# A change to a kernel

A Trainium2 kernel in raw Bass. Each change is traced through the code before it is run; then its result is given, and at the end why.

## The inputs

From the reference program:

~~~python
kernel_name = 'mk_pixart_seq_d2_seqx_r8_b7dfe6'
~~~

The reference program's inputs, by name, type and shape:

~~~text
x: float32 [16, 128, 128]
ctx_1024: float32 [16, 128, 128]
cond_1024: float32 [16, 128]
L0_xcond_Wq: float32 [128, 128]
L0_xcond_bq: float32 [128]
L0_xcond_Wkv: float32 [128, 256]
L0_xcond_bkv: float32 [256]
L0_xcond_Wp: float32 [128, 128]
L0_xcond_bp: float32 [128]
L0_xcond_Wss_q: float32 [128, 256]
L0_xcond_bss_q: float32 [256]
L0_xcond_Wss_kv: float32 [128, 256]
L0_xcond_bss_kv: float32 [256]
L1_xcond_W_mod: float32 [128, 768]
L1_xcond_b_mod: float32 [768]
L1_xcond_W_qkv: float32 [128, 384]
L1_xcond_b_qkv: float32 [384]
L1_xcond_W_proj: float32 [128, 128]
L1_xcond_b_proj: float32 [128]
L1_xcond_W_qc: float32 [128, 128]
L1_xcond_b_qc: float32 [128]
L1_xcond_W_kvc: float32 [128, 256]
L1_xcond_b_kvc: float32 [256]
L1_xcond_W_cproj: float32 [128, 128]
L1_xcond_b_cproj: float32 [128]
L1_xcond_W_mlp1: float32 [128, 512]
L1_xcond_b_mlp1: float32 [512]
L1_xcond_W_mlp2: float32 [512, 128]
L1_xcond_b_mlp2: float32 [128]
~~~

## The kernel

This version passes the check below. Parts that the changes do not touch are left out, as marked.

~~~python
from contextlib import ExitStack
import concourse.bass as bass
from concourse import mybir
F32 = mybir.dt.float32
BF16 = mybir.dt.bfloat16
U32 = mybir.dt.uint32
ALU = mybir.AluOpType
ACT = mybir.ActivationFunctionType
AX = mybir.AxisListType
CROSS0, SELF1, CROSS1 = range(3)
LAYERS = 3
EPS = (1e-5, 1e-6, 1e-6, 1e-6)
B, T, H = 16, 128, 128
HEADS = 16
D = H // HEADS
PAIRS = HEADS // 2
HALF = 64
MLP = 4
UNITS = LAYERS * B
PER = 4
GROUPS = UNITS // PER
MLP_GROUPS = B // PER
TOK = PER * T
CHUNK = HEADS // 2
CP = CHUNK // 2
Q_PART = (0, 0, 0, 1, 1, 2)
K_PART = (0, 1, 2, 0, 1, 0)
TERMS = len(Q_PART)
SROWS = TERMS * D
MROWS = SROWS + 2
STACKS = 3
MOVES = 2 * TERMS
MISC = 3
R_Q, R_K, R_V = (0, 3, 6), (1, 4, 7), (2, 5, 8)
R_SSQ, R_SSKV, R_MOD, R_MLP1, ROWS = 9, 11, 13, 19, 23
M_SCALE = (0, 5, None, 7)
M_SHIFT = (1, 4, None, 6)
M_KV_SCALE, M_KV_SHIFT = 2, 3
def build(nc, x, ctx_1024, cond_1024, L0_xcond_Wq, L0_xcond_bq, L0_xcond_Wkv, L0_xcond_bkv,
# ... lines 40 to 47 left out
    def row(v):
        return v.rearrange("(r n) -> r n", n=H)
    with ExitStack() as stack:
        def sb(name, shape, dt=F32):
            return stack.enter_context(nc.sbuf_tensor(name, shape, dt))
        def sem(name):
            return stack.enter_context(nc.semaphore(name))
        score_ps = stack.enter_context(nc.psum_tensor("score_ps", [128, 2, 512], F32))
        keyed_ps = stack.enter_context(nc.psum_tensor("keyed_ps", [128, 2, 512], F32))
        attn_ps = stack.enter_context(nc.psum_tensor("attn_ps", [128, 512], F32))
        misc_ps = stack.enter_context(nc.psum_tensor("misc_ps", [128, MISC, 512], F32))
        xs = sb("xs", [T, B, H])
# ... lines 60 to 64 left out
        w1, w2 = sb("w1", [H, MLP * H]), sb("w2", [H, MLP, H])
        w_qk = sb("w_qk", [H, LAYERS, 2, H])
        brow, brow_p = sb("brow", [ROWS, H]), sb("brow_p", [ROWS, H])
        bcol, bcol_p = sb("bcol", [H, ROWS]), sb("bcol_p", [H, ROWS])
        b_out = sb("b_out", [128, 4, H])
        b_gate = sb("b_gate", [128, 2, H])
        c_raw, c_exp, c_sig = sb("c_raw", [B, H]), sb("c_exp", [B, H]), sb("c_sig", [B, H])
        c_silu = sb("c_silu", [B, H])
        c_col, c_rep = sb("c_col", [H, B]), sb("c_rep", [H, B, 128])
        mod = sb("mod", [H, 8, B])
        gate = sb("gate", [128, B, 2, H])
        ident, ident_b = sb("ident", [128, 128]), sb("ident_b", [128, 128], BF16)
# ... lines 77 to 83 left out
        rest = sb("rest", [128, 2, TOK])
        stack_q = sb("stack_q", [128, STACKS, PAIRS, TOK], BF16)
        stack_k = sb("stack_k", [128, STACKS, PAIRS, TOK], BF16)
        values = sb("values", [T, STACKS, PER, HEADS, D + 1])
        neg_max = sb("neg_max", [T, 2, 2, PAIRS])
        max_parts = sb("max_parts", [T, 2, 2, 2, PAIRS], BF16)
        max_rows = sb("max_rows", [2 * HEADS, 2, T], BF16)
        probs = sb("probs", [T, 3, CHUNK * T])
        r_sum = sb("r_sum", [T, 2, HEADS])
        attn = sb("attn", [T, 2, H])
        attn_t = sb("attn_t", [H, 2, T])
        x_bias = sb("x_bias", [T, 2, H])
        branch = sb("branch", [T, 2, H])
        mlp_in = sb("mlp_in", [H, B, T])
        hidden = sb("hidden", [H, 2, MLP, 4 * T])
        mlp_out = sb("mlp_out", [T, 2, 4, H])
        loaded = {n: sem("loaded_" + n) for n in (
            "cond", "brow", "wss", "wmod", "wA", "wB", "wC", "w1", "w2", "bout")}
        x_in = [sem(f"x_in{i}") for i in range(4)]
        c_in = [sem(f"c_in{i}") for i in range(4)]
        consts_ready, stack_ones, values_ones = sem("consts_ready"), sem("stack_ones"), sem("values_ones")
# ... lines 105 to 110 left out
        qk_ps, hi_ready, rest_ready, split_ready = sem("qk_ps"), sem("hi_ready"), sem("rest_ready"), sem("split_ready")
# ... lines 112 to 115 left out
            sem("score_done"), sem("max_done"), sem("max_split"), sem("max_ps"), sem("max_row_ready"))
        max_landed = [sem(f"max_landed{i}") for i in range(4)]
        keyed_done, probs_ready, attn_done = sem("keyed_done"), sem("probs_ready"), sem("attn_done")
        sum_inv, attn_ready, attn_t_ps, attn_t_ready = (
            sem("sum_inv"), sem("attn_ready"), sem("attn_t_ps"), sem("attn_t_ready"))
        proj_ps, branch_added, x_bias_ready, gated = (
            sem("proj_ps"), sem("branch_added"), sem("x_bias_ready"), sem("gated"))
        hidden_ps, hidden_ready, mlp_ps, mlp_biased, mlp_gated = (
            sem("hidden_ps"), sem("hidden_ready"), sem("mlp_ps"), sem("mlp_biased"), sem("mlp_gated"))
        x_final, stored = sem("x_final"), sem("stored")
        block = stack.enter_context(nc.Block())
        FIRST, LAST = -10, UNITS + 5
        def unit(u):
            return 0 <= u < UNITS
        def front_at(tick, step):
            g, left = divmod(tick - step + 10, PER)
            return g if left == 0 and 0 <= g < GROUPS + MLP_GROUPS and (g < GROUPS or step < 2) else None
        def layer(g):
            return g // (B // PER)
        def batches(g):
            b = PER * (g % (B // PER))
            return b, b + PER
        NORMS = [(g, n) for g in range(GROUPS + MLP_GROUPS) for n in range(2)
                 if n == 0 or layer(g) in (CROSS0, CROSS1)]
        def norms_to(g, n):
            return NORMS.index((g, n)) + 1
        def stat_steps_to(g, n):
            return sum(1 if (layer(a), m) == (CROSS1, 1) else 2 * PER + 1 for a, m in NORMS[:norms_to(g, n)])
        def at_tick(tick):
            g1, g2, g3 = (front_at(tick, i) for i in (1, 2, 3))
            return ([("norm", g1, 0)] * (g1 is not None)
                    + [("norm", g2, 1)] * (g2 is not None and (g2, 1) in NORMS)
                    + [("k", g3)] * (g3 is not None) + [("gate", tick)] * (0 <= tick < B)
                    + [("q", g2)] * (g2 is not None) + [("v", g3)] * (g3 is not None)
                    + [("attn", tick - 1)] * unit(tick - 1) + [("max", tick + 2)] * unit(tick + 2)
                    + [("proj", tick - 1)] * unit(tick - 1))
        MISC_ORDER = [("bias",), ("mod",)] + [use for tick in range(FIRST, LAST) for use in at_tick(tick)]
        read_by = {"bias": lambda: (bias_cols, 3), "mod": lambda: (mod_ready, 2),
                   "norm": lambda g, n: (normed_t_ready, norms_to(g, n)),
                   "q": lambda g: (rest_ready, 2 * g + 1), "k": lambda g: (rest_ready, 2 * g + 2),
                   "v": lambda g: (v_ready, g + 1), "gate": lambda b: (gate_ready, b + 1),
                   "attn": lambda u: (attn_t_ready, u + 1), "max": lambda u: (max_row_ready, u + 1),
                   "proj": lambda u: (branch_added, u + 1)}
        def misc(*use):
            return misc_ps[:, MISC_ORDER.index(use) % MISC, :]
        def q_in_place(eng, g):
            eng.wait_ge(q_landed[g % STACKS], 16 * MOVES * (g // STACKS + 1))
        def k_in_place(eng, g):
            eng.wait_ge(k_landed[g % STACKS], 16 * MOVES * (g // STACKS + 1))
        def max_rows_landed(eng, u):
            eng.wait_ge(max_landed[u % 4], 32 * (u // 4 + 1))
        @block.sync
        def _(sp):
            for i in range(4):
                sp.dma_start(xs[:, 4 * i:4 * i + 4, :], x_d[:, 4 * i:4 * i + 4, :]).then_inc(x_in[i], 16)
                sp.dma_start(cs[:, 4 * i:4 * i + 4, :], ctx_d[:, 4 * i:4 * i + 4, :]).then_inc(c_in[i], 16)
                if i == 0:
                    sp.dma_start(wq0[:, :], L0_xcond_Wq).then_inc(loaded["wA"], 16)
                    sp.dma_start(wkv0[:, :], L0_xcond_Wkv).then_inc(loaded["wA"], 16)
                    sp.dma_start(wp0[:, :], L0_xcond_Wp).then_inc(loaded["wA"], 16)
            sp.dma_start(wqkv[:, :], L1_xcond_W_qkv).then_inc(loaded["wB"], 16)
            sp.dma_start(wproj[:, :], L1_xcond_W_proj).then_inc(loaded["wB"], 16)
            sp.dma_start(wqc[:, :], L1_xcond_W_qc).then_inc(loaded["wC"], 16)
            sp.dma_start(wkvc[:, :], L1_xcond_W_kvc).then_inc(loaded["wC"], 16)
            sp.dma_start(wcproj[:, :], L1_xcond_W_cproj).then_inc(loaded["wC"], 16)
            sp.dma_start(w1[:, :], L1_xcond_W_mlp1).then_inc(loaded["w1"], 16)
            sp.dma_start(w2[:, :, :], L1_xcond_W_mlp2.rearrange("(c p) n -> p c n", p=H)).then_inc(loaded["w2"], 16)
            def move_parts(g, n, parity):
                if parity == 0:
                    sp.wait_ge(hi_ready, 2 * g + n + 1)
                    sp.wait_ge(split_ready, 2 * (2 * g + n + 1))
                    if n == 1:
                        sp.wait_ge(stack_ones, min(g, STACKS - 1) + 1)
                    if g >= STACKS:
                        sp.wait_ge(keyed_done, 2 * PER * (g - STACKS + 1))
                at = HALF * parity
                dst, part, landed = ((stack_q, Q_PART, q_landed), (stack_k, K_PART, k_landed))[n]
                for t in range(TERMS):
                    sp.dma_start(dst[at + D * t:at + D * (t + 1), g % STACKS, :, :],
                                 parts[at:at + HALF, n, part[t], :]).then_inc(landed[g % STACKS], 16)
            def move_max(u):
                sp.wait_ge(max_row_ready, u + 1)
                if u >= PER * STACKS:
                    sp.wait_ge(keyed_done, 2 * (u - PER * STACKS) + 2)
                j = u % PER
                for e in range(2):
                    sp.dma_start(stack_q[HALF * e + SROWS:HALF * e + MROWS, u // PER % STACKS, :, T * j:T * (j + 1)],
                                 max_rows[2 * PAIRS * e:2 * PAIRS * (e + 1), u % 2, :]).then_inc(max_landed[u % 4], 16)
            for tick in range(FIRST, LAST):
                if unit(tick + 2):
                    move_max(tick + 2)
                for step in (3, 4, 5, 6):
                    if front_at(tick, step) is not None:
                        move_parts(front_at(tick, step), (step - 3) // 2, (step - 3) % 2)
            for q in range(4):
                sp.wait_ge(x_final, q + 1)
                sp.dma_start(out_d[:, 4 * q:4 * q + 4, :], xs[:, 4 * q:4 * q + 4, :]).then_inc(stored, 16)
            sp.wait_ge(stored, 16 * 4)
        @block.tensor
        def _(pe):
            misc_taken = [0]
            def take_misc(*use):
                n = misc_taken[0]
                assert MISC_ORDER[n] == use
                if n >= MISC:
                    kind, *which = MISC_ORDER[n - MISC]
                    pe.wait_ge(*read_by[kind](*which))
                misc_taken[0] += 1
                return misc(*use)
            def setup():
                pe.wait_ge(consts_ready, 4)
                pe.wait_ge(loaded["brow"], 16 * 9)
                pe.wait_ge(rows_permuted, 1)
                ps = take_misc("bias")
                pe.transpose(ps[:, 0:ROWS], brow[:, :], ident[0:ROWS, 0:ROWS])
                pe.transpose(ps[:, 32:32 + ROWS], brow_p[:, :], ident[0:ROWS, 0:ROWS])
                pe.wait_ge(cond_step, 3)
                pe.transpose(ps[:, 64:64 + B], c_silu[:, :], ident[0:B, 0:B]).then_inc(setup_ps, 1)
                pe.wait_ge(bias_cols, 3)
                pe.wait_ge(loaded["wss"], 32)
                pe.wait_ge(loaded["wmod"], 16)
                ps = take_misc("mod")
                blocks = [wssq[:, 0:H], wssq[:, H:2 * H], wsskv[:, 0:H], wsskv[:, H:2 * H]]
                blocks += [wmod[:, i * H:(i + 1) * H] for i in (0, 1, 3, 4)]
                for m, w in enumerate(blocks):
                    mm = pe.matmul(ps[:, B * m:B * (m + 1)], w, c_col[:, :], start=True, stop=True)
                mm.then_inc(setup_ps, 1)
            def gates(b):
                if b == 0:
                    pe.wait_ge(cond_rep, 1)
                ps = take_misc("gate", b)
                w = wmod[:, :].rearrange("k (a n) -> k a n", n=H)[:, 2:6:3, :]
                pe.matmul(ps[:, 0:2 * H], c_rep[:, b, :], w, start=True, stop=True).then_inc(gate_ps, 1)
            def transpose_normed(g, n):
                pe.wait_ge(normed_ready, norms_to(g, n))
                ps = take_misc("norm", g, n)
                for j in range(PER):
                    mm = pe.transpose(ps[:, j * T:(j + 1) * T], normed[:, n, j, :], ident[:, :])
                mm.then_inc(normed_ps, 1)
# ... lines 255 to 270 left out
            def scores(u, c):
                g, j, n = u // PER, u % PER, 2 * u + c
                if c == 0 and j == 0:
                    q_in_place(pe, g)
                    k_in_place(pe, g)
                if n >= 1:
                    pe.wait_ge(max_done, n)
                cols = slice(T * j, T * (j + 1))
                for a in range(CP):
                    for e in range(2):
                        rows = slice(HALF * e, HALF * e + SROWS)
                        mm = pe.matmul(score_ps[:, e, a * T:(a + 1) * T],
                                       stack_q[rows, g % STACKS, CP * c + a, cols],
                                       stack_k[rows, g % STACKS, CP * c + a, cols], start=True, stop=True)
                mm.then_inc(score_done, 1)
            def turn_max(u):
                pe.wait_ge(max_split, 2 * (u + 1))
                ps = take_misc("max", u)
                pe.transpose(ps[0:2 * HEADS, 0:T // 2].bitcast(BF16),
                             max_parts[:, u % 2, :, :, :].rearrange("t e i p -> t (e i p)"),
                             ident_b[:, :]).then_inc(max_ps, 1)
            def keyed_scores(u, c):
# ... lines 293 to 298 left out
                for a in range(CP):
                    for e in range(2):
                        rows = slice(HALF * e, HALF * e + MROWS)
                        mm = pe.matmul(keyed_ps[:, e, a * T:(a + 1) * T],
                                       stack_k[rows, g % STACKS, CP * c + a, cols],
                                       stack_q[rows, g % STACKS, CP * c + a, cols], start=True, stop=True)
                mm.then_inc(keyed_done, 1)
            def attend(u, c):
                n = 2 * u + c
                if c == 0 and u % PER == 0:
                    pe.wait_ge(v_ready, u // PER + 1)
                    if u < PER * STACKS:
                        pe.wait_ge(values_ones, 1)
                pe.wait_ge(probs_ready, n + 1)
                if c == 0 and u >= 1:
                    pe.wait_ge(attn_ready, u)
                for a in range(CP):
                    for e in range(2):
                        h = 2 * (CP * c + a) + e
                        mm = pe.matmul(attn_ps[:, h * (D + 1):(h + 1) * (D + 1)],
                                       probs[:, n % 3, (CP * e + a) * T:(CP * e + a + 1) * T],
                                       values[:, u // PER % STACKS, u % PER, h, :], start=True, stop=True)
                mm.then_inc(attn_done, 1)
            def turn_attn(u):
                pe.wait_ge(attn_ready, u + 1)
                pe.transpose(take_misc("attn", u)[:, 0:T], attn[:, u % 2, :], ident[:, :]).then_inc(attn_t_ps, 1)
            def project_out(u):
                w = (wp0, wproj, wcproj)[u // B]
                if u % B == 0:
                    pe.wait_ge(loaded[("wA", "wB", "wC")[u // B]], (48, 32, 48)[u // B])
                pe.wait_ge(attn_t_ready, u + 1)
                pe.matmul(take_misc("proj", u)[:, 0:H], attn_t[:, u % 2, :], w[:, :], start=True, stop=True).then_inc(proj_ps, 1)
            def mlp_up(q):
                if q == 0:
                    pe.wait_ge(loaded["w1"], 16)
                pe.wait_ge(normed_t_ready, norms_to(GROUPS + q, 0))
                for c in range(MLP):
                    n = MLP * q + c
                    if n >= 2:
                        pe.wait_ge(hidden_ready, n - 1)
                    else:
                        pe.wait_ge(probs_ready, 2 * UNITS)
                    pe.matmul(keyed_ps[:, n % 2, :], w1[:, c * H:(c + 1) * H],
                              mlp_in[:, 4 * q:4 * q + 4, :], start=True, stop=True).then_inc(hidden_ps, 1)
            def mlp_down(q):
                if q == 0:
                    pe.wait_ge(loaded["w2"], 16)
                pe.wait_ge(hidden_ready, MLP * (q + 1))
                if q >= 2:
                    pe.wait_ge(mlp_biased, q - 1)
                for j in range(4):
                    for c in range(MLP):
                        mm = pe.matmul(score_ps[:, q % 2, j * H:(j + 1) * H], hidden[:, q % 2, c, j * T:(j + 1) * T],
                                       w2[:, c, :], start=(c == 0), stop=(c == MLP - 1))
                mm.then_inc(mlp_ps, 1)
            setup()
            for tick in range(FIRST, LAST):
                g1, g2, g3 = (front_at(tick, i) for i in (1, 2, 3))
# ... lines 357 to 371 left out
                    scores(tick + 2, 1)
                if 0 <= tick < B:
                    gates(tick)
                if unit(tick):
                    attend(tick, 0)
                if g2 is not None:
                    project_qk(g2, 0)
# ... lines 379 to 383 left out
                    turn_max(tick + 2)
                if unit(tick - 1):
                    project_out(tick - 1)
            for q in range(5):
                if q < 4:
                    mlp_up(q)
                if q >= 1:
                    mlp_down(q - 1)
        @block.scalar
        def _(act):
            act.dma_start(c_raw[:, :], cond_1024).then_inc(loaded["cond"], 16)
            for r, b in ((R_Q[0], L0_xcond_bq), (R_K[0], L0_xcond_bkv), (R_Q[1], L1_xcond_b_qkv),
                         (R_Q[2], L1_xcond_b_qc), (R_K[2], L1_xcond_b_kvc), (R_SSQ, L0_xcond_bss_q),
                         (R_SSKV, L0_xcond_bss_kv), (R_MOD, L1_xcond_b_mod), (R_MLP1, L1_xcond_b_mlp1)):
                act.dma_start(brow[r:r + b.shape[0] // H, :], row(b)).then_inc(loaded["brow"], 16)
            act.dma_start(wssq[:, :], L0_xcond_Wss_q).then_inc(loaded["wss"], 16)
            act.dma_start(wsskv[:, :], L0_xcond_Wss_kv).then_inc(loaded["wss"], 16)
            act.dma_start(wmod[:, :], L1_xcond_W_mod).then_inc(loaded["wmod"], 16)
            for i, b in enumerate((L0_xcond_bp, L1_xcond_b_proj, L1_xcond_b_cproj, L1_xcond_b_mlp2)):
                act.dma_start(b_out[:, i, :], row(b).broadcast_to([128, H])).then_inc(loaded["bout"], 16)
            for i in range(2):
                r = 2 + 3 * i
                act.dma_start(b_gate[:, i, :], row(L1_xcond_b_mod)[r:r + 1, :].broadcast_to([128, H])).then_inc(loaded["bout"], 16)
            act.wait_ge(loaded["cond"], 16)
            act.activation(c_exp[:, :], c_raw[:, :], ACT.Exp, scale=-1.0).then_inc(cond_exp, 1)
            def modulate(g, n):
                s = layer(g)
                act.wait_ge(normed_ps, norms_to(g, n))
                if g >= 1 and s < LAYERS:
                    act.wait_ge(v_ps, g)
                    act.wait_ge(qk_ps, 2 * g + n)
                if g == 0:
                    act.wait_ge(mod_ready, 4)
                ps = misc("norm", g, n)
                if s == CROSS1:
                    act.activation(normed_t[:, n, :, :].rearrange("h j t -> h (j t)"), ps, ACT.Copy).then_inc(normed_t_ready, 1)
                    return
                scale, shift = (M_KV_SCALE, M_KV_SHIFT) if n else (M_SCALE[s], M_SHIFT[s])
                for j, b in enumerate(range(*batches(g))):
                    dst = mlp_in[:, b, :] if s == LAYERS else normed_t[:, n, j, :]
                    last = act.activation(dst, ps[:, j * T:(j + 1) * T], ACT.Identity,
                                          bias=mod[:, shift, b:b + 1], scale=mod[:, scale, b:b + 1])
                last.then_inc(normed_t_ready, 1)
            def first_part(g, n):
                s = layer(g)
                act.wait_ge(qk_ps, 2 * g + n + 1)
                if g >= 1:
                    (q_in_place, k_in_place)[n](act, g - 1)
# ... lines 432 to 434 left out
                act.activation(parts[:, n, 0, :], misc("qk"[n], g), ACT.Identity,
                               bias=bcol_p[:, r:r + 1]).then_inc(hi_ready, 1)
            def copy_values(g):
                act.wait_ge(v_ps, g + 1)
                if g == 0:
                    act.wait_ge(values_ones, 1)
                if g >= STACKS:
                    act.wait_ge(attn_done, 2 * PER * (g - STACKS + 1))
                act.activation(values[:, g % STACKS, :, :, 0:D],
                               misc("v", g).rearrange("t (j h d) -> t j h d", j=PER, d=D),
                               ACT.Copy).then_inc(v_ready, 1)
            def exponentials(u, c):
                n = 2 * u + c
                act.wait_ge(keyed_done, n + 1)
                if n >= 3:
                    act.wait_ge(attn_done, n - 2)
                act.activation(probs[:, n % 3, :], keyed_ps[:, :, :].rearrange("t e n -> t (e n)"),
                               ACT.Exp, scale=float(D) ** -0.5).then_inc(probs_ready, 1)
            def attn_with_bias(u):
                act.wait_ge(attn_t_ps, u + 1)
                if u >= 2:
                    act.wait_ge(proj_ps, u - 1)
                r = R_V[u // B]
                act.activation(attn_t[:, u % 2, :], misc("attn", u)[:, 0:T], ACT.Identity,
                               bias=bcol[:, r:r + 1]).then_inc(attn_t_ready, 1)
            for tick in range(FIRST, LAST):
                g1, g2, g3 = (front_at(tick, i) for i in (1, 2, 3))
                if unit(tick):
                    exponentials(tick, 0)
                if g1 is not None:
                    modulate(g1, 0)
                if g2 is not None and (g2, 1) in NORMS:
                    modulate(g2, 1)
# ... lines 468 to 474 left out
                    copy_values(g3)
                if unit(tick - 1):
                    attn_with_bias(tick - 1)
            for q in range(4):
                for c in range(MLP):
                    act.wait_ge(hidden_ps, MLP * q + c + 1)
                    if q >= 2 and c == 0:
                        act.wait_ge(mlp_ps, q - 1)
                    act.activation(hidden[:, q % 2, c, :], keyed_ps[:, c % 2, :], ACT.Gelu_apprx_tanh,
                                   bias=bcol[:, R_MLP1 + c:R_MLP1 + c + 1]).then_inc(hidden_ready, 1)
        @block.vector
        def _(dve):
            stat_steps = [0]
            def stat(ins):
                ins.then_inc(stat_step, 1)
                stat_steps[0] += 1
            for i in range(STACKS):
                dve.memset(stack_k[:, i, :, :].rearrange("p a n -> p (a n)").bitcast(U32), 0x3F803F80).then_inc(stack_ones, 1)
            dve.wait_ge(cond_exp, 1)
            dve.tensor_scalar(c_sig[:, :], c_exp[:, :], 1.0, None, ALU.add).then_inc(cond_step, 1)
            dve.wait_ge(cond_step, 1)
            dve.reciprocal(c_exp[:, :], c_sig[:, :]).then_inc(cond_step, 1)
            dve.wait_ge(cond_step, 2)
            dve.tensor_tensor(c_silu[:, :], c_raw[:, :], c_exp[:, :], ALU.mult).then_inc(cond_step, 1)
            dve.wait_ge(setup_ps, 1)
            dve.tensor_copy(bcol[:, :], misc("bias")[:, 0:ROWS]).then_inc(bias_cols, 1)
            dve.tensor_copy(bcol_p[:, :], misc("bias")[:, 32:32 + ROWS]).then_inc(bias_cols, 1)
            dve.tensor_copy(c_col[:, :], misc("bias")[:, 64:64 + B]).then_inc(bias_cols, 1)
            dve.wait_ge(bias_cols, 3)
            dve.wait_ge(setup_ps, 2)
            for m, n, r in ((0, 6, R_SSQ), (6, 2, R_MOD + 3)):
                dve.tensor_tensor(mod[:, m:m + n, :], misc("mod")[:, B * m:B * (m + n)].rearrange("h (m b) -> h m b", b=B),
                                  bcol[:, r:r + n].unsqueeze(2).broadcast_to([H, n, B]), ALU.add).then_inc(mod_ready, 1)
            dve.wait_ge(mod_ready, 2)
            for m, n in ((0, 2), (5, 2)):
                dve.tensor_scalar(mod[:, m:m + 2 * n - 1:2, :], mod[:, m:m + 2 * n - 1:2, :], 1.0, None,
                                  ALU.add).then_inc(mod_ready, 1)
            def norm_input(g, n):
                b0, b1 = batches(g)
                return (cs, c_mv[:, b0:b1, :]) if n else (xs, x_mv)
            def norm_stats(g, n):
                s = layer(g)
                b0, b1 = batches(g)
                src, mv = norm_input(g, n)
                if s == CROSS0:
                    dve.wait_ge((x_in, c_in)[n][g], 16)
                if s in (SELF1, LAYERS) and n == 0:
                    dve.wait_ge(branch_added, B * (s - 1) + b1)
                if s == CROSS1 and n == 0:
                    dve.wait_ge(gated, 2 * b1)
                if (s, n) != (CROSS1, 1):
                    for j in range(PER):
                        stat(dve.bn_stats(stats[:, n, j, :], src[:, b0 + j, :]))
                    dve.wait_ge(stat_step, stat_steps[0])
                    for j in range(PER):
                        stat(dve.bn_aggr(mv[:, j, :], stats[:, n, j, :]))
                    dve.wait_ge(stat_step, stat_steps[0])
                stat(dve.tensor_scalar(var_eps[:, n, :], mv[:, :, 1], EPS[s], None, ALU.add))
                assert stat_steps[0] == stat_steps_to(g, n)
            def normalise(g, n):
                b0, b1 = batches(g)
                src, mv = norm_input(g, n)
                dve.wait_ge(rstd_ready, norms_to(g, n))
                if g >= 1:
                    dve.wait_ge(normed_ps, norms_to(g, n) - 1)
                for j in range(PER):
                    ins = dve.tensor_scalar(normed[:, n, j, :], src[:, b0 + j, :], mv[:, j, 0:1],
                                            rstd[:, n, j:j + 1], ALU.subtract, ALU.mult)
                ins.then_inc(normed_ready, 1)
            def leave_rest(g, n):
                dve.wait_ge(hi_ready, 2 * g + n + 1)
                r = (R_Q, R_K)[n][layer(g)]
                if g >= 1:
                    dve.wait_ge(split_ready, 2 * (2 * (g - 1) + n + 1))
                dve.scalar_tensor_tensor(out=rest[:, n, :], in0=misc("qk"[n], g), scalar=bcol_p[:, r:r + 1],
                                         in1=parts[:, n, 0, :], op0=ALU.add, op1=ALU.subtract).then_inc(rest_ready, 1)
            def row_max(u, c):
                dve.wait_ge(score_done, 2 * u + c + 1)
                if u >= 2 and c == 0:
                    dve.wait_ge(max_split, 2 * (u - 1))
                dve.tensor_reduce(neg_max[:, u % 2, :, CP * c:CP * (c + 1)],
                                  score_ps[:, :, :].rearrange("t e (a k) -> t e a k", k=T), AX.X, ALU.max,
                                  negate=True).then_inc(max_done, 1)
            def copy_max_rows(u):
                dve.wait_ge(max_ps, u + 1)
                if u >= 2:
                    max_rows_landed(dve, u - 2)
                dve.tensor_copy(max_rows[:, u % 2, :], misc("max", u)[0:2 * HEADS, 0:T // 2].bitcast(BF16)).then_inc(max_row_ready, 1)
            def divide(u):
                dve.wait_ge(attn_done, 2 * u + 2)
                o = attn_ps[:, 0:HEADS * (D + 1)].rearrange("t (h d) -> t h d", d=D + 1)
                dve.reciprocal(r_sum[:, u % 2, :], o[:, :, D]).then_inc(sum_inv, 1)
                dve.wait_ge(sum_inv, u + 1)
                if u >= 2:
                    dve.wait_ge(attn_t_ps, u - 1)
                dve.tensor_tensor(attn[:, u % 2, :].rearrange("t (h d) -> t h d", d=D), o[:, :, 0:D],
                                  r_sum[:, u % 2, :].unsqueeze(2).broadcast_to([T, HEADS, D]),
                                  ALU.mult).then_inc(attn_ready, 1)
            def add_branch(u):
                s, b = u // B, u % B
                dve.wait_ge(proj_ps, u + 1)
                if s == SELF1:
                    if b >= 2:
                        dve.wait_ge(gated, 2 * (b - 1))
                    dve.tensor_tensor(branch[:, u % 2, :], misc("proj", u)[:, 0:H], b_out[:, 1, :], ALU.add).then_inc(branch_added, 1)
                else:
                    dve.wait_ge(x_bias_ready, b + 1 + (B if s == CROSS1 else 0))
                    dve.tensor_tensor(xs[:, b, :], misc("proj", u)[:, 0:H], x_bias[:, u % 2, :], ALU.add).then_inc(branch_added, 1)
            def copy_gates(b):
                dve.wait_ge(gate_ps, b + 1)
                if b == 0:
                    dve.wait_ge(loaded["bout"], 16 * 6)
                dve.tensor_tensor(gate[:, b, :, :].rearrange("t a h -> t (a h)"), misc("gate", b)[:, 0:2 * H],
                                  b_gate[:, :, :].rearrange("t a h -> t (a h)"), ALU.add).then_inc(gate_ready, 1)
            for tick in range(FIRST, LAST):
                g0, g1, g2, g3 = (front_at(tick, i) for i in range(4))
                norm = (g0, 0) if g0 is not None else (g1, 1) if (g1, 1) in NORMS else None
                if unit(tick + 2):
                    row_max(tick + 2, 0)
                if unit(tick - 1):
                    divide(tick - 1)
                if norm:
                    norm_stats(*norm)
                if g3 is not None:
# ... lines 599 to 602 left out
                    normalise(*norm)
                if 0 <= tick < B:
                    copy_gates(tick)
                if tick == -3:
                    dve.tensor_copy(c_rep[:, :, :], c_col[:, :].unsqueeze(2).broadcast_to([H, B, 128])).then_inc(cond_rep, 1)
                if g2 is not None:
                    leave_rest(g2, 0)
                if unit(tick + 2):
                    copy_max_rows(tick + 2)
                if unit(tick - 1):
                    add_branch(tick - 1)
            for q in range(4):
                dve.wait_ge(mlp_ps, q + 1)
                if q >= 2:
                    dve.wait_ge(x_final, q - 1)
                dve.tensor_tensor(mlp_out[:, q % 2, :, :], score_ps[:, q % 2, :].rearrange("t (j h) -> t j h", h=H),
                                  b_out[:, 3, :].unsqueeze(1).broadcast_to([T, 4, H]), ALU.add).then_inc(mlp_biased, 1)
                dve.wait_ge(mlp_biased, q + 1)
                dve.tensor_tensor(mlp_out[:, q % 2, :, :], mlp_out[:, q % 2, :, :], gate[:, 4 * q:4 * q + 4, 1, :],
                                  ALU.mult).then_inc(mlp_gated, 1)
                dve.wait_ge(mlp_gated, q + 1)
                dve.tensor_tensor(xs[:, 4 * q:4 * q + 4, :], mlp_out[:, q % 2, :, :], xs[:, 4 * q:4 * q + 4, :],
                                  ALU.add).then_inc(x_final, 1)
        @block.gpsimd
        def _(pool):
            pool.memset(ident[:, :], 0.0).then_inc(consts_ready, 1)
            pool.wait_ge(consts_ready, 1)
            pool.affine_select(out=ident[:, :], in_=ident[:, :], compare_op=ALU.not_equal, fill=1.0, base=0,
                               pattern=[[-1, 128]], channel_multiplier=1).then_inc(consts_ready, 1)
            pool.wait_ge(consts_ready, 2)
            pool.tensor_copy(ident_b[:, :], ident[:, :]).then_inc(consts_ready, 1)
            pool.memset(minus_half[:, :], -0.5).then_inc(consts_ready, 1)
            pool.memset(values[:, :, :, :, :], 1.0).then_inc(values_ones, 1)
            pool.wait_ge(loaded["brow"], 16 * 9)
            pool.tensor_copy(brow_p[:, :].rearrange("r (e d p) -> r e d p", e=2, d=D),
                             brow[:, :].rearrange("r (p e d) -> r e d p", e=2, d=D)).then_inc(rows_permuted, 1)
            def permute_weights(s):
                pool.wait_ge(loaded[("wA", "wB", "wC")[s]], (48, 32, 48)[s])
                for n, w in enumerate(((wq0[:, :], wkv0[:, 0:H]), (wqkv[:, 0:H], wqkv[:, H:2 * H]),
                                       (wqc[:, :], wkvc[:, 0:H]))[s]):
                    pool.tensor_copy(w_qk[:, s, n, :].rearrange("k (e d p) -> k e d p", e=2, d=D),
                                     w.rearrange("k (p e d) -> k e d p", e=2, d=D)).then_inc(w_permuted, 1)
            permute_weights(0)
            def inverse_root(g, n):
                pool.wait_ge(stat_step, stat_steps_to(g, n))
                if g >= 1:
                    pool.wait_ge(normed_ready, norms_to(g, n) - 1)
                pool.tensor_tensor(rstd[:, n, :], var_eps[:, n, :], minus_half[:, :], ALU.pow).then_inc(rstd_ready, 1)
# ... lines 651 to 666 left out
            def add_out_bias(u):
                s, b = u // B, u % B
                if u == 0:
                    pool.wait_ge(loaded["bout"], 16 * 6)
                if s == CROSS0 and b % 4 == 0:
                    pool.wait_ge(x_in[b // 4], 16)
                if s == CROSS1:
                    pool.wait_ge(gated, 2 * (b + 1))
                if u >= 2 and s == CROSS0 or s == CROSS1 and b >= 2:
                    pool.wait_ge(branch_added, u - 1)
                pool.tensor_tensor(x_bias[:, u % 2, :], xs[:, b, :], b_out[:, s, :], ALU.add).then_inc(x_bias_ready, 1)
            def add_gated(u):
                b = u - B
                pool.wait_ge(branch_added, u + 1)
                pool.wait_ge(gate_ready, b + 1)
                pool.tensor_tensor(branch[:, u % 2, :], branch[:, u % 2, :], gate[:, b, 0, :], ALU.mult).then_inc(gated, 1)
                pool.wait_ge(gated, 2 * b + 1)
                pool.tensor_tensor(xs[:, b, :], xs[:, b, :], branch[:, u % 2, :], ALU.add).then_inc(gated, 1)
            for tick in range(FIRST, LAST):
                g0, g1, g2, g3 = (front_at(tick, i) for i in range(4))
# ... lines 687 to 701 left out
_INS = ['x', 'ctx_1024', 'cond_1024', 'L0_xcond_Wq', 'L0_xcond_bq', 'L0_xcond_Wkv', 'L0_xcond_bkv', 'L0_xcond_Wp',
# ... lines 703 to 706 left out
_OUTS = [((16, 128, 128), 'float32')]
def kernel(**inputs):
# ... lines 709 to 714 left out
    for name in _INS:
        a = _np.ascontiguousarray(inputs[name])
        arrays[f"in_{name}_dram"] = a
        args.append(nc.dram_tensor(f"in_{name}_dram", a.shape, _mybir.dt.from_np(a.dtype), kind="ExternalInput").ap())
    for i, (shape, dtype) in enumerate(_OUTS):
        dt = _mybir.dt.from_np(_np.dtype(dtype))
        args.append(nc.dram_tensor(f"out_{i}_dram", shape, dt, kind="ExternalOutput").ap())
# ... lines 722 to 726 left out
~~~

## The check

Each version is built for the chip and then run in the instruction-level simulator with its race detector on. The run must end, and the outputs must be finite and agree with the reference within bounds. A version can fail by a data race, a semaphore race, a deadlock, NaN or inf, wrong values, a read of memory that it has not written, or a refusal by the build. The simulator fills memory that was never written with NaN and refuses most reads of bytes that still belong to an earlier tile.

## Change 1, to the kernel above

~~~diff
--- before.py
+++ after.py
@@ -30,9 +30,10 @@
 MROWS = SROWS + 2
 STACKS = 3
 MOVES = 2 * TERMS
+QUAD = 32
 MISC = 3
 R_Q, R_K, R_V = (0, 3, 6), (1, 4, 7), (2, 5, 8)
-R_SSQ, R_SSKV, R_MOD, R_MLP1, ROWS = 9, 11, 13, 19, 23
+R_SSQ, R_SSKV, R_MOD, R_MLP1, R_MLP2, ROWS = 9, 11, 13, 19, 23, 24
 M_SCALE = (0, 5, None, 7)
 M_SHIFT = (1, 4, None, 6)
 M_KV_SCALE, M_KV_SHIFT = 2, 3
@@ -66,7 +67,7 @@
         w_qk = sb("w_qk", [H, LAYERS, 2, H])
         brow, brow_p = sb("brow", [ROWS, H]), sb("brow_p", [ROWS, H])
         bcol, bcol_p = sb("bcol", [H, ROWS]), sb("bcol_p", [H, ROWS])
-        b_out = sb("b_out", [128, 4, H])
+        b_out = sb("b_out", [128, LAYERS, H])
         b_gate = sb("b_gate", [128, 2, H])
         c_raw, c_exp, c_sig = sb("c_raw", [B, H]), sb("c_exp", [B, H]), sb("c_sig", [B, H])
         c_silu = sb("c_silu", [B, H])
@@ -84,19 +85,20 @@
         rest = sb("rest", [128, 2, TOK])
         stack_q = sb("stack_q", [128, STACKS, PAIRS, TOK], BF16)
         stack_k = sb("stack_k", [128, STACKS, PAIRS, TOK], BF16)
-        values = sb("values", [T, STACKS, PER, HEADS, D + 1])
+        values = sb("values", [T, STACKS, PER, HEADS, QUAD])
         neg_max = sb("neg_max", [T, 2, 2, PAIRS])
         max_parts = sb("max_parts", [T, 2, 2, 2, PAIRS], BF16)
         max_rows = sb("max_rows", [2 * HEADS, 2, T], BF16)
         probs = sb("probs", [T, 3, CHUNK * T])
+        summed = sb("summed", [128, 2, 4, T])
         r_sum = sb("r_sum", [T, 2, HEADS])
         attn = sb("attn", [T, 2, H])
         attn_t = sb("attn_t", [H, 2, T])
         x_bias = sb("x_bias", [T, 2, H])
         branch = sb("branch", [T, 2, H])
-        mlp_in = sb("mlp_in", [H, B, T])
+        mlp_in = c_rep
         hidden = sb("hidden", [H, 2, MLP, 4 * T])
-        mlp_out = sb("mlp_out", [T, 2, 4, H])
+        mlp_t, mlp_out = sb("mlp_t", [H, 2, 4 * T]), sb("mlp_out", [T, 2, 4 * H])
         loaded = {n: sem("loaded_" + n) for n in (
             "cond", "brow", "wss", "wmod", "wA", "wB", "wC", "w1", "w2", "bout")}
         x_in = [sem(f"x_in{i}") for i in range(4)]
@@ -116,12 +118,13 @@
             sem("score_done"), sem("max_done"), sem("max_split"), sem("max_ps"), sem("max_row_ready"))
         max_landed = [sem(f"max_landed{i}") for i in range(4)]
         keyed_done, probs_ready, attn_done = sem("keyed_done"), sem("probs_ready"), sem("attn_done")
+        summed_ready, turned_ps = sem("summed_ready"), sem("turned_ps")
         sum_inv, attn_ready, attn_t_ps, attn_t_ready = (
             sem("sum_inv"), sem("attn_ready"), sem("attn_t_ps"), sem("attn_t_ready"))
         proj_ps, branch_added, x_bias_ready, gated = (
             sem("proj_ps"), sem("branch_added"), sem("x_bias_ready"), sem("gated"))
-        hidden_ps, hidden_ready, mlp_ps, mlp_biased, mlp_gated = (
-            sem("hidden_ps"), sem("hidden_ready"), sem("mlp_ps"), sem("mlp_biased"), sem("mlp_gated"))
+        hidden_ps, hidden_ready, mlp_ps, mlp_t_ready, mlp_turned, mlp_gated = (
+            sem("hidden_ps"), sem("hidden_ready"), sem("mlp_ps"), sem("mlp_t_ready"), sem("mlp_turned"), sem("mlp_gated"))
         x_final, stored = sem("x_final"), sem("stored")
         block = stack.enter_context(nc.Block())
         FIRST, LAST = -10, UNITS + 5
@@ -146,14 +149,17 @@
             return ([("norm", g1, 0)] * (g1 is not None)
                     + [("norm", g2, 1)] * (g2 is not None and (g2, 1) in NORMS)
                     + [("k", g3)] * (g3 is not None) + [("gate", tick)] * (0 <= tick < B)
+                    + [("out", tick - 1)] * unit(tick - 1)
                     + [("q", g2)] * (g2 is not None) + [("v", g3)] * (g3 is not None)
                     + [("attn", tick - 1)] * unit(tick - 1) + [("max", tick + 2)] * unit(tick + 2)
                     + [("proj", tick - 1)] * unit(tick - 1))
         MISC_ORDER = [("bias",), ("mod",)] + [use for tick in range(FIRST, LAST) for use in at_tick(tick)]
+        MISC_ORDER += [("mlp", q) for q in range(4)]
         read_by = {"bias": lambda: (bias_cols, 3), "mod": lambda: (mod_ready, 2),
                    "norm": lambda g, n: (normed_t_ready, norms_to(g, n)),
                    "q": lambda g: (rest_ready, 2 * g + 1), "k": lambda g: (rest_ready, 2 * g + 2),
                    "v": lambda g: (v_ready, g + 1), "gate": lambda b: (gate_ready, b + 1),
+                   "out": lambda u: (attn_ready, u + 1), "mlp": lambda q: (mlp_gated, q + 1),
                    "attn": lambda u: (attn_t_ready, u + 1), "max": lambda u: (max_row_ready, u + 1),
                    "proj": lambda u: (branch_added, u + 1)}
         def misc(*use):
@@ -224,7 +230,7 @@
                 return misc(*use)
             def setup():
                 pe.wait_ge(consts_ready, 4)
-                pe.wait_ge(loaded["brow"], 16 * 9)
+                pe.wait_ge(loaded["brow"], 16 * 10)
                 pe.wait_ge(rows_permuted, 1)
                 ps = take_misc("bias")
                 pe.transpose(ps[:, 0:ROWS], brow[:, :], ident[0:ROWS, 0:ROWS])
@@ -308,17 +314,24 @@
                 if c == 0 and u % PER == 0:
                     pe.wait_ge(v_ready, u // PER + 1)
                     if u < PER * STACKS:
-                        pe.wait_ge(values_ones, 1)
+                        pe.wait_ge(values_ones, 2)
                 pe.wait_ge(probs_ready, n + 1)
                 if c == 0 and u >= 1:
-                    pe.wait_ge(attn_ready, u)
+                    pe.wait_ge(summed_ready, u)
                 for a in range(CP):
                     for e in range(2):
                         h = 2 * (CP * c + a) + e
-                        mm = pe.matmul(attn_ps[:, h * (D + 1):(h + 1) * (D + 1)],
-                                       probs[:, n % 3, (CP * e + a) * T:(CP * e + a + 1) * T],
-                                       values[:, u // PER % STACKS, u % PER, h, :], start=True, stop=True)
+                        at, slot = QUAD * (h % 4), h // 4
+                        mm = pe.matmul(attn_ps[at:at + QUAD, slot * T:(slot + 1) * T],
+                                       values[:, u // PER % STACKS, u % PER, h, :],
+                                       probs[:, n % 3, (CP * e + a) * T:(CP * e + a + 1) * T], start=True, stop=True)
                 mm.then_inc(attn_done, 1)
+            def turn_summed(u):
+                pe.wait_ge(summed_ready, u + 1)
+                ps = take_misc("out", u)
+                for i in range(4):
+                    mm = pe.transpose(ps[:, i * 128:(i + 1) * 128], summed[:, u % 2, i, :], ident[:, :])
+                mm.then_inc(turned_ps, 1)
             def turn_attn(u):
                 pe.wait_ge(attn_ready, u + 1)
                 pe.transpose(take_misc("attn", u)[:, 0:T], attn[:, u % 2, :], ident[:, :]).then_inc(attn_t_ps, 1)
@@ -345,12 +358,17 @@
                     pe.wait_ge(loaded["w2"], 16)
                 pe.wait_ge(hidden_ready, MLP * (q + 1))
                 if q >= 2:
-                    pe.wait_ge(mlp_biased, q - 1)
+                    pe.wait_ge(mlp_t_ready, q - 1)
+                for c in range(MLP):
+                    mm = pe.matmul(score_ps[:, q % 2, :], w2[:, c, :], hidden[:, q % 2, c, :],
+                                   start=(c == 0), stop=(c == MLP - 1))
+                mm.then_inc(mlp_ps, 1)
+            def turn_mlp(q):
+                pe.wait_ge(mlp_t_ready, q + 1)
+                ps = take_misc("mlp", q)
                 for j in range(4):
-                    for c in range(MLP):
-                        mm = pe.matmul(score_ps[:, q % 2, j * H:(j + 1) * H], hidden[:, q % 2, c, j * T:(j + 1) * T],
-                                       w2[:, c, :], start=(c == 0), stop=(c == MLP - 1))
-                mm.then_inc(mlp_ps, 1)
+                    mm = pe.transpose(ps[:, j * H:(j + 1) * H], mlp_t[:, q % 2, j * T:(j + 1) * T], ident[:, :])
+                mm.then_inc(mlp_turned, 1)
             setup()
             for tick in range(FIRST, LAST):
                 g1, g2, g3 = (front_at(tick, i) for i in (1, 2, 3))
@@ -372,6 +390,8 @@
                     scores(tick + 2, 1)
                 if 0 <= tick < B:
                     gates(tick)
+                if unit(tick - 1):
+                    turn_summed(tick - 1)
                 if unit(tick):
                     attend(tick, 0)
                 if g2 is not None:
@@ -384,22 +404,25 @@
                     turn_max(tick + 2)
                 if unit(tick - 1):
                     project_out(tick - 1)
-            for q in range(5):
+            for q in range(6):
                 if q < 4:
                     mlp_up(q)
-                if q >= 1:
+                if 1 <= q < 5:
                     mlp_down(q - 1)
+                if q >= 2:
+                    turn_mlp(q - 2)
         @block.scalar
         def _(act):
             act.dma_start(c_raw[:, :], cond_1024).then_inc(loaded["cond"], 16)
             for r, b in ((R_Q[0], L0_xcond_bq), (R_K[0], L0_xcond_bkv), (R_Q[1], L1_xcond_b_qkv),
                          (R_Q[2], L1_xcond_b_qc), (R_K[2], L1_xcond_b_kvc), (R_SSQ, L0_xcond_bss_q),
-                         (R_SSKV, L0_xcond_bss_kv), (R_MOD, L1_xcond_b_mod), (R_MLP1, L1_xcond_b_mlp1)):
+                         (R_SSKV, L0_xcond_bss_kv), (R_MOD, L1_xcond_b_mod), (R_MLP1, L1_xcond_b_mlp1),
+                         (R_MLP2, L1_xcond_b_mlp2)):
                 act.dma_start(brow[r:r + b.shape[0] // H, :], row(b)).then_inc(loaded["brow"], 16)
             act.dma_start(wssq[:, :], L0_xcond_Wss_q).then_inc(loaded["wss"], 16)
             act.dma_start(wsskv[:, :], L0_xcond_Wss_kv).then_inc(loaded["wss"], 16)
             act.dma_start(wmod[:, :], L1_xcond_W_mod).then_inc(loaded["wmod"], 16)
-            for i, b in enumerate((L0_xcond_bp, L1_xcond_b_proj, L1_xcond_b_cproj, L1_xcond_b_mlp2)):
+            for i, b in enumerate((L0_xcond_bp, L1_xcond_b_proj, L1_xcond_b_cproj)):
                 act.dma_start(b_out[:, i, :], row(b).broadcast_to([128, H])).then_inc(loaded["bout"], 16)
             for i in range(2):
                 r = 2 + 3 * i
@@ -437,7 +460,7 @@
             def copy_values(g):
                 act.wait_ge(v_ps, g + 1)
                 if g == 0:
-                    act.wait_ge(values_ones, 1)
+                    act.wait_ge(values_ones, 2)
                 if g >= STACKS:
                     act.wait_ge(attn_done, 2 * PER * (g - STACKS + 1))
                 act.activation(values[:, g % STACKS, :, :, 0:D],
@@ -450,6 +473,12 @@
                     act.wait_ge(attn_done, n - 2)
                 act.activation(probs[:, n % 3, :], keyed_ps[:, :, :].rearrange("t e n -> t (e n)"),
                                ACT.Exp, scale=float(D) ** -0.5).then_inc(probs_ready, 1)
+            def copy_summed(u):
+                act.wait_ge(attn_done, 2 * u + 2)
+                if u >= 2:
+                    act.wait_ge(turned_ps, u - 1)
+                act.activation(summed[:, u % 2, :, :].rearrange("p s t -> p (s t)"), attn_ps[:, :],
+                               ACT.Copy).then_inc(summed_ready, 1)
             def attn_with_bias(u):
                 act.wait_ge(attn_t_ps, u + 1)
                 if u >= 2:
@@ -461,6 +490,8 @@
                 g1, g2, g3 = (front_at(tick, i) for i in (1, 2, 3))
                 if unit(tick):
                     exponentials(tick, 0)
+                if unit(tick - 1):
+                    copy_summed(tick - 1)
                 if g1 is not None:
                     modulate(g1, 0)
                 if g2 is not None and (g2, 1) in NORMS:
@@ -475,6 +506,12 @@
                     copy_values(g3)
                 if unit(tick - 1):
                     attn_with_bias(tick - 1)
+            def mlp_out_bias(q):
+                act.wait_ge(mlp_ps, q + 1)
+                if q >= 2:
+                    act.wait_ge(mlp_turned, q - 1)
+                act.activation(mlp_t[:, q % 2, :], score_ps[:, q % 2, :], ACT.Identity,
+                               bias=bcol[:, R_MLP2:R_MLP2 + 1]).then_inc(mlp_t_ready, 1)
             for q in range(4):
                 for c in range(MLP):
                     act.wait_ge(hidden_ps, MLP * q + c + 1)
@@ -482,6 +519,9 @@
                         act.wait_ge(mlp_ps, q - 1)
                     act.activation(hidden[:, q % 2, c, :], keyed_ps[:, c % 2, :], ACT.Gelu_apprx_tanh,
                                    bias=bcol[:, R_MLP1 + c:R_MLP1 + c + 1]).then_inc(hidden_ready, 1)
+                if q >= 1:
+                    mlp_out_bias(q - 1)
+            mlp_out_bias(3)
         @block.vector
         def _(dve):
             stat_steps = [0]
@@ -561,8 +601,8 @@
                     max_rows_landed(dve, u - 2)
                 dve.tensor_copy(max_rows[:, u % 2, :], misc("max", u)[0:2 * HEADS, 0:T // 2].bitcast(BF16)).then_inc(max_row_ready, 1)
             def divide(u):
-                dve.wait_ge(attn_done, 2 * u + 2)
-                o = attn_ps[:, 0:HEADS * (D + 1)].rearrange("t (h d) -> t h d", d=D + 1)
+                dve.wait_ge(turned_ps, u + 1)
+                o = misc("out", u).rearrange("t (h d) -> t h d", d=QUAD)
                 dve.reciprocal(r_sum[:, u % 2, :], o[:, :, D]).then_inc(sum_inv, 1)
                 dve.wait_ge(sum_inv, u + 1)
                 if u >= 2:
@@ -583,7 +623,7 @@
             def copy_gates(b):
                 dve.wait_ge(gate_ps, b + 1)
                 if b == 0:
-                    dve.wait_ge(loaded["bout"], 16 * 6)
+                    dve.wait_ge(loaded["bout"], 16 * 5)
                 dve.tensor_tensor(gate[:, b, :, :].rearrange("t a h -> t (a h)"), misc("gate", b)[:, 0:2 * H],
                                   b_gate[:, :, :].rearrange("t a h -> t (a h)"), ALU.add).then_inc(gate_ready, 1)
             for tick in range(FIRST, LAST):
@@ -591,8 +631,6 @@
                 norm = (g0, 0) if g0 is not None else (g1, 1) if (g1, 1) in NORMS else None
                 if unit(tick + 2):
                     row_max(tick + 2, 0)
-                if unit(tick - 1):
-                    divide(tick - 1)
                 if norm:
                     norm_stats(*norm)
                 if g3 is not None:
@@ -603,6 +641,8 @@
                     normalise(*norm)
                 if 0 <= tick < B:
                     copy_gates(tick)
+                if unit(tick - 1):
+                    divide(tick - 1)
                 if tick == -3:
                     dve.tensor_copy(c_rep[:, :, :], c_col[:, :].unsqueeze(2).broadcast_to([H, B, 128])).then_inc(cond_rep, 1)
                 if g2 is not None:
@@ -612,17 +652,15 @@
                 if unit(tick - 1):
                     add_branch(tick - 1)
             for q in range(4):
-                dve.wait_ge(mlp_ps, q + 1)
+                dve.wait_ge(mlp_turned, q + 1)
                 if q >= 2:
                     dve.wait_ge(x_final, q - 1)
-                dve.tensor_tensor(mlp_out[:, q % 2, :, :], score_ps[:, q % 2, :].rearrange("t (j h) -> t j h", h=H),
-                                  b_out[:, 3, :].unsqueeze(1).broadcast_to([T, 4, H]), ALU.add).then_inc(mlp_biased, 1)
-                dve.wait_ge(mlp_biased, q + 1)
-                dve.tensor_tensor(mlp_out[:, q % 2, :, :], mlp_out[:, q % 2, :, :], gate[:, 4 * q:4 * q + 4, 1, :],
-                                  ALU.mult).then_inc(mlp_gated, 1)
+                dve.tensor_tensor(mlp_out[:, q % 2, :].rearrange("t (j h) -> t j h", h=H),
+                                  misc("mlp", q).rearrange("t (j h) -> t j h", h=H),
+                                  gate[:, 4 * q:4 * q + 4, 1, :], ALU.mult).then_inc(mlp_gated, 1)
                 dve.wait_ge(mlp_gated, q + 1)
-                dve.tensor_tensor(xs[:, 4 * q:4 * q + 4, :], mlp_out[:, q % 2, :, :], xs[:, 4 * q:4 * q + 4, :],
-                                  ALU.add).then_inc(x_final, 1)
+                dve.tensor_tensor(xs[:, 4 * q:4 * q + 4, :].rearrange("t j h -> t (j h)"), mlp_out[:, q % 2, :],
+                                  xs[:, 4 * q:4 * q + 4, :].rearrange("t j h -> t (j h)"), ALU.add).then_inc(x_final, 1)
         @block.gpsimd
         def _(pool):
             pool.memset(ident[:, :], 0.0).then_inc(consts_ready, 1)
@@ -632,8 +670,7 @@
             pool.wait_ge(consts_ready, 2)
             pool.tensor_copy(ident_b[:, :], ident[:, :]).then_inc(consts_ready, 1)
             pool.memset(minus_half[:, :], -0.5).then_inc(consts_ready, 1)
-            pool.memset(values[:, :, :, :, :], 1.0).then_inc(values_ones, 1)
-            pool.wait_ge(loaded["brow"], 16 * 9)
+            pool.wait_ge(loaded["brow"], 16 * 10)
             pool.tensor_copy(brow_p[:, :].rearrange("r (e d p) -> r e d p", e=2, d=D),
                              brow[:, :].rearrange("r (p e d) -> r e d p", e=2, d=D)).then_inc(rows_permuted, 1)
             def permute_weights(s):
@@ -643,6 +680,9 @@
                     pool.tensor_copy(w_qk[:, s, n, :].rearrange("k (e d p) -> k e d p", e=2, d=D),
                                      w.rearrange("k (p e d) -> k e d p", e=2, d=D)).then_inc(w_permuted, 1)
             permute_weights(0)
+            pool.memset(values[:, :, :, :, :], 0.0).then_inc(values_ones, 1)
+            pool.wait_ge(values_ones, 1)
+            pool.memset(values[:, :, :, :, D], 1.0).then_inc(values_ones, 1)
             def inverse_root(g, n):
                 pool.wait_ge(stat_step, stat_steps_to(g, n))
                 if g >= 1:
@@ -667,7 +707,7 @@
             def add_out_bias(u):
                 s, b = u // B, u % B
                 if u == 0:
-                    pool.wait_ge(loaded["bout"], 16 * 6)
+                    pool.wait_ge(loaded["bout"], 16 * 5)
                 if s == CROSS0 and b % 4 == 0:
                     pool.wait_ge(x_in[b // 4], 16)
                 if s == CROSS1:
~~~

### Trace

1. The hunks in order.
- `QUAD = 32`; `R_MLP2 = 23`, `ROWS = 24`; `b_out` has 3 rows.
- `values` has a last dim of 32; `summed` and `mlp_t` are new; `mlp_out` is flat; `mlp_in = c_rep`.
- Semaphores `summed_ready`, `turned_ps`, `mlp_t_ready` and `mlp_turned` are new; `mlp_biased` goes.
- `MISC_ORDER` gains `("out", u)` and `("mlp", q)`, with `read_by` entries.
- PE: brow count 10, `attend` with swapped operands into column tiles, `turn_summed`, transposed `mlp_down`, `turn_mlp`.
- ACT: a tenth brow load, three b_out loads, `values_ones` 2, `copy_summed`, `mlp_out_bias`.
- DVE: `divide` reads `misc("out", u)` and moves after `copy_gates`; bout count 5; MLP tail rewritten.
- Pool: brow 10, bout 5, `values` memsets moved and split.

2. Do the load counts agree? The brow list has ten entries and both printed waits say `16 * 10`. bout gets 3 + 2 = 5 and both printed waits say `16 * 5`. `b_out[:, s, :]` uses s = 0 or 2, and SELF1 uses row 1. `brow[23:24]` takes the 128 values of mlp2's bias. The transposes fill misc columns 0:24, 32:56 and 64:80 without overlap, so `bcol[:, 23]` is written by the DVE copy of `ROWS` columns before any use.

3. Who writes `values`? Pool sets all to 0.0, waits `values_ones` 1, then sets column `D` to 1.0 and reaches 2. `copy_values(0)` and `attend` wait for 2. ACT writes only `0:D`, so column 8 stays one and 9..31 stay zero for all three slots. Both increments come from Pool with a wait between them, so no other increment can satisfy that wait.

4. Is the new `attend` legal and complete? The stationary operand is `values[..., h, :]`, [128, 32]; the moving operand is `probs`, [128, 128]; the output is 32 partitions by 128 columns. Head 0 goes to partitions 0:32, slot 0; head 7 to 96:128, slot 1; head 15 to 96:128, slot 3. The Trainium skill's TensorE page allows column tiles at output starts 0/32/64/96. c = 0 covers slots 0 and 1, c = 1 covers slots 2 and 3, so all 128 × 512 words are written. Each matmul is its own start/stop group. A later start in the bank clears bits, not the data, as the skill's PSUM page states, and nothing accumulates here.

5. Does the layout come back right? `keyed_ps` is [key, query], since `stack_k` is stationary, so values.T @ probs gives [d, query]. Row 32(h%4)+d of slot h//4 goes through the transpose to column 128(h//4)+32(h%4)+d = 32h+d. `divide` views `(h d)` with d = 32, takes column 8 as the sum and 0:8 as values. The layout closes.

6. Can `attn_ps` or `summed` be overwritten early? `copy_summed(u)` waits `attn_done` 2u+2, after both halves. `attend(u+1, 0)` waits `summed_ready` u+1, so PE never writes the bank while ACT reads it. For u = 2, `copy_summed` waits `turned_ps` 1, which is `turn_summed(0)`, the last reader of half 0. `turn_summed(u)` waits `summed_ready` u+1. The removed `attn_ready` wait protected DVE's old read of `attn_ps`, which no longer exists.

7. Is the misc ring consistent? Printed PE order in a tick is `gates`, `turn_summed`, `attend`, `project_qk(g2, 0)`, left-out lines, `turn_max`, `project_out`; the list puts "out" between gate and q. `project_qk` and `project_v` are left out, as are parts of the loops; they are unchanged. The "out" bank is released by `attn_ready` u+1, after DVE's second read of `o`.

8. Could the reordering hang a tick? Tick 17, uses k, out 16, v, attn 16, max 19, proj 16: out waits attn 15, v waits max 18, attn waits proj 15, max waits k, proj waits out 16. Tick 2, uses gate 2, out 1, attn 1, max 4, proj 1: out waits max 3, attn waits proj 0, max waits gate 2. DVE does `copy_gates(2)` before `divide(1)`, and PE does `gates` before `turn_summed`, so both orders agree. Tick 4 adds norm and q: proj waits q, released by `leave_rest(g2, 0)`, which precedes `add_branch` on DVE. Tick 3, norm before gate: attn waits norm, released by `modulate` ahead of `attn_with_bias` on ACT.

9. Does `copy_summed` block ACT in a cycle? At tick t it needs `attn_done` 2t, that is `attend(t-1, 1)`. That call is in left-out PE lines, but the old `divide(t-1)` used the same count at tick t. Before it, `exponentials(t, 0)` needs only `keyed_done`, which `attend(t, 0)` needed already. No wait there names `turn_summed(t-1)`; the `turned_ps` wait names unit t-3. No new cycle appears in the printed lines.

10. Is the alias safe? `c_rep` is [H, B, 128] and `mlp_in` was [H, B, T] with T = 128. DVE writes it at tick -3, PE reads it in `gates` at ticks 0..15, and ACT writes it in `modulate(12, 0)` at tick 39 after `normed_ps` has counted that tick's transposes. The skill says matmuls complete in program order, so the gates have finished. `mlp_up(q)` waits `normed_t_ready` for its group. The alias closes.

11. The MLP tail. `mlp_down`: `w2[:, c, :]` stationary and `hidden` [128, 512] moving give [out column, 512 tokens] in one bank, accumulating over c. The bias is then per partition, which `bcol[:, 23:24]` supplies. Four transposes give [t, (j h)], matching `gate[:, 4q:4q+4, 1, :]`. Only one input of DVE's multiply is PSUM.

12. Tail order. PE: up0; up1, down0; up2, down1, turn0; up3, down2, turn1; down3, turn2; turn3. ACT: gelu 0, gelu 1, bias 0, gelu 2, bias 1, gelu 3, bias 2, bias 3. up2's third chunk needs `hidden_ready` 9, which follows bias 0, which needs `mlp_ps` 1 from down0, already issued. up3's third chunk needs 13, after bias 1, after down1. down2 waits `mlp_t_ready` 1. bias 2 waits `mlp_turned` 1 from turn0. Mlp 0 waits attn 47, mlp 1 proj 47, mlp 2 norm 15, mlp 3 `mlp_gated` 1. All are reached.

13. Are the tail buffers safe? `mlp_t[q%2]` is rewritten after `mlp_turned` q-1; `score_ps[:, q%2]` after `mlp_t_ready` q-1; `mlp_out[q%2]` after `x_final` q-1. `hidden` keeps its `mlp_ps` wait, and the new `mlp_down` still increments after its last read.

14. Space: `values` +17,664 bytes, `summed` +4,096, `mlp_t` +4,096, the alias -8,192, `b_out` -512: about +17 KiB per partition. Declarations are partly left out, so an exact total cannot be formed; the visible sizes plus the shapes implied by the DMAs stay near, but below, the 208 KiB that the skill gives. PSUM is still 2+2+1+3 = 8 banks.

15. Weighing: no printed line yields a race, hang or wrong layout. The riskiest new access is PE's overwrite of `attn_ps` against ACT's read, closed by `pe.wait_ge(summed_ready, u)`. Residual doubt lies with SBUF space and the left-out loop lines. The forecast is a pass.

Verdict before the run: it passes the check (chance of passing: 83 in 100).

### Result

The version deadlocked.

~~~text
DeadlockException: Deadlock detected!
simulate(): machine quiescent with 13 timeline(s) still parked — deadlock:
  Core 0: ACT waits for PE, PE waits for ACT.
  Core 0: ACT is stuck at I-4629 (Activation, kernel.py:447): qk_ps (Sem136) is 6 and must be >= 7. PE I-1113 (Matmult, kernel.py:267) would add 1, but PE is stuck at it; 17 more instructions would add to it.
  Core 0: PE is stuck at I-1113 (Matmult, kernel.py:267): normed_t_ready (Sem135) is 7 and must be >= 8. ACT I-4632 (Activation, kernel.py:447) would add 1, but comes 3 instructions after I-4629, where ACT is stuck; 16 more instructions would add to it.
  Core 0: SP is stuck at I-170 (DMACopy, kernel.py:208): max_row_ready (Sem152) is 6 and must be >= 7. DVE I-5639 (TensorCopy, kernel.py:602) would add 1, but comes 3 instructions after I-5635, where DVE is stuck; 41 more instructions would add to it.
  Core 0: PL is stuck at I-6772 (EventSemaphore, just before kernel.py:704): rest_ready (Sem138) is 6 and must be >= 7. DVE I-5636 (TensorScalarPtr
~~~

## Trying a fix

ACT's numbers fit `modulate(3, 1)` at tick 4: it waits for `qk_ps` 2*3 + 1 = 7, and its fourth activation brings `normed_t_ready` to 8. PE's matmul would add `qk_ps` 7, so it is likely in q(3). With `MISC` 3, the new `("out", 3)` makes the uses norm(3, 1), gate 4, out 3, q 3. Now q(3) reuses norm(3, 1)'s bank and waits for `normed_t_ready` 8: a cycle. Step 8 missed this pair. The SP lines and the cut PL lines name likely victims.

A repair can let norm(3, 1) be read before q(3). The counts run q(g), k(g), so 2*g already covers k(g-1), and `v_ps` covers v(g-1). The extra `n` waits for q(g), which likely reads half 0 only. Reordering the ring would touch left-out lines. The same line serves groups 1 to 11.

~~~diff
--- before.py
+++ after.py
@@ -435,5 +435,5 @@
                 if g >= 1 and s < LAYERS:
                     act.wait_ge(v_ps, g)
-                    act.wait_ge(qk_ps, 2 * g + n)
+                    act.wait_ge(qk_ps, 2 * g)
                 if g == 0:
                     act.wait_ge(mod_ready, 4)
~~~

`modulate(3, 1)` now needs `qk_ps` 6, which the message shows reached, so it can release the bank to q(3). The new risk is a race on `normed_t[:, 1]` if left-out lines let q(g) read it, or if another access leaned on the stricter wait. Later ticks lose the gate or the norm(g, 1) use, and their printed ring order shows no cycle. A wrong value behind the deadlock remains possible. Chance of passing: 85 in 100.

The patched version passed the check.

The run confirms that asking for `2 * g` removes the cycle, and no race was reported on `normed_t`, though the patched version was not run on a chip. The patch cures the fault and keeps the whole change; it gives up only the order of `modulate(g, 1)` after the q projection of its own group. That q reads half 0 was inferred from left-out lines. Another place to mend, not run here, is the order of "out" and "q" in the ring. The list in `at_tick` and the calls `turn_summed(tick - 1)` and `project_qk(g2, 0)` are printed, so that mend need not touch left-out lines, as the try said it would.

## Why change 1 failed

What decides is the code's own ring rule: a use may take a bank only after the use `MISC` places earlier has been read, so that reader may not wait for the new use. Before the change q 3 waited on the preceding tick's proj, and at tick 0 there is still no "out". A chip would hang too: the Trainium skill's page on hangs lists unsatisfiable semaphore waits as a cause.

The trace in hindsight. Step 8 failed. It took up the right tick, "Tick 4 adds norm and q: proj waits q, released by `leave_rest(g2, 0)`", but never asked what q itself waits for. It took agreeing engine orders as enough and left out the `qk_ps` wait of ACT in `modulate`.

The same step misplaced tick 17: there out 16 waits max 18, v waits proj 15, attn 16 waits k, max 19 waits out 16 and proj 16 waits v. The step's list was off by one place. Step 9's "No new cycle appears" covered `copy_summed` only, and step 15 leaned on both. Step 9 also says that `exponentials(t, 0)` "needs only `keyed_done`", but its printed lines wait for `attn_done` at n - 2 as well, from n = 3 on; that slip did not decide the result. The tail counts in step 12 hold on a recount.

To carry over. When an entry is inserted into a rotating bank order, recount for each entry of each kind of tick which earlier use it now waits on, and then read every wait of that use's reader, and every wait ahead of it on its engine, for a count that the waiting entry, or anything its own engine issues after it, must supply.
